# A change to a kernel

A Trainium2 kernel in raw Bass. Each change is traced through the code before it is run; then its result is given, and at the end why.

## The inputs

From the reference program:

~~~python
kernel_name = 'mk_decoder_preln_d1_seqx_r4_12dfd0'
~~~

The reference program's inputs, by name, type and shape:

~~~text
x: float32 [8, 256, 256]
ctx_1024: float32 [8, 256, 256]
mask_BxSxS2_bk1: bool [8, 256, 256]
L0_attn_W_K: float32 [16, 64, 256]
L0_attn_W_Q: float32 [16, 64, 256]
L0_attn_W_V: float32 [16, 64, 256]
L0_attn_W_O: float32 [256, 1024]
L0_xattn_wq: float32 [256, 256]
L0_xattn_bq: float32 [256]
L0_xattn_wk: float32 [256, 256]
L0_xattn_bk: float32 [256]
L0_xattn_wv: float32 [256, 256]
L0_xattn_bv: float32 [256]
L0_xattn_wo: float32 [256, 256]
L0_xattn_bo: float32 [256]
L0_ffn_router_w: float32 [8, 256]
L0_ffn_router_b: float32 [8]
L0_ffn_w1: float32 [8, 2048, 256]
L0_ffn_b1: float32 [8, 2048]
L0_ffn_w2: float32 [8, 256, 1024]
L0_ffn_b2: float32 [8, 256]
~~~

## The kernel

This version passes the check below. Parts that the changes do not touch are left out, as marked.

~~~python
from contextlib import ExitStack
import concourse.bass as bass
from concourse import mybir
F32 = mybir.dt.float32
BF16 = mybir.dt.bfloat16
I32 = mybir.dt.int32
U8 = mybir.dt.uint8
ALU = mybir.AluOpType
ACT = mybir.ActivationFunctionType
AX_X = mybir.AxisListType.X
P = 128
B, S, D = 8, 256, 256
T = S // P
KT = D // P
H, DH = 16, 64
PAIRS = H // 2
CDH = D // H
HPC = P // CDH
GROUP = 4
E, HID = 8, 1024
TOK = B * S
EPS = 1e-5
BIG = 1e30
XBIG = 1e20
REGION = TOK + P
NTILE = 2 * TOK // P + E - 1
NTAB = NTILE + 1
PAIRED = (NTILE - 3) // 2
L1_ORDER = (0, 2, 1, 3)
ROW = D + E + 1
U = 2 * H
S_RING, P_RING = 3, 8
T_RING = 4
QK_FILLS, FILLS = 8, 12
ROUTER_AT = {0: (0, 1), 1: (2,), 2: (3,), 7: (4, 5), 8: (6, 7), 9: (8, 9), 10: (10, 11), 11: (12, 13),
             12: (14, 15, 16), 14: (17, 18), 15: (19, 20), 16: (21, 22), 17: (23, 24), 18: (25, 26, 27)}
ROUTER_STEPS = 28
RSTD_AT, TURN_AT, EVAC_AT, LOGITS_AT, EXP_AT, RANK_AT = 0, 4, 4, 6, 13, 15
LAG_T, LAG_V = 4, 5
class Signal:
    def __init__(self, sem, per, off=0):
        self.sem, self.per, self.off = sem, per, off
    def at(self, b, n):
        return b * self.per + (n + self.off)
def build(nc, x, ctx_t, mask, wq, wk, wv, wo, cwq, cwk, cwv, cwo, cbq, cbk, cbv, cbo,
          rw, rb, w1, b1, w2, b2, out):
    stack = ExitStack()
    with stack:
        def sb(name, shape, dt=F32):
            return stack.enter_context(nc.sbuf_tensor(name, shape, dt))
        def sig(name, per, off=0):
            return Signal(stack.enter_context(nc.semaphore(name)), per, off)
        bank = [stack.enter_context(nc.psum_tensor(f"bank{i}", [P, 512], F32)) for i in range(8)]
        dispatched = nc.dram_tensor("dispatched", [E * REGION + P, ROW], F32).ap()
        w_qkv = sb("w_qkv", [P, 3, KT, H * DH])
        wo_sb = sb("wo_sb", [P, PAIRS, D])
        cw = sb("cw", [P, 4, KT, D])
        cbq_sb = sb("cbq_sb", [P, KT])
# ... lines 59 to 65 left out
        before = sb("before", [P, P], BF16)
# ... lines 67 to 72 left out
        x_in = sb("x_in", [P, T, D])
        x_norm = sb("x_norm", [P, T, D])
        x_norm_T = sb("x_norm_T", [P, KT, S])
        ctxT_in = sb("ctxT_in", [P, KT, S])
        mask_in = sb("mask_in", [P, T, S], U8)
        cmask = sb("cmask", [P, T, S])
        xn = sb("xn", [P, T, D])
        xnT = sb("xnT", [P, KT, S])
        q_pad = sb("q_pad", [P, PAIRS, 2, S])
        k_T = sb("k_T", [P, PAIRS, S])
        v_sb = sb("v_sb", [P, T, H * DH])
        z_T = sb("z_T", [P, PAIRS, S])
        x1 = sb("x1", [P, T, D])
        cq_T = sb("cq_T", [P, KT, S])
        cq_pad = sb("cq_pad", [P, KT, HPC, S])
# ... lines 88 to 163 left out
        xn_ready = [sig(f"xn{i}_ready", 1) for i in (1, 2, 3)]
# ... lines 165 to 167 left out
        q_evac = sig("q_evac", 8)
        kv_evac = sig("kv_evac", 8)
        scores_ready = sig("scores_ready", U)
        masked_ready = sig("masked_ready", U, 3)
# ... lines 172 to 178 left out
        o_evac = sig("o_evac", PAIRS + H // GROUP, 2)
        attn_out = sig("attn_out", 1)
        x1_done = sig("x1_done", 1)
# ... lines 182 to 208 left out
        table_chain = stack.enter_context(nc.semaphore("table_chain"))
# ... lines 210 to 227 left out
        NW = 15
        def evacs(u):
            return (u + 1) // 4, u + 1 - (u + 1) // 4
        def wait_evac(eng, b, u):
            if u % 4 == 3:
                eng.wait_ge(pt_evac_act.sem, pt_evac_act.at(b, evacs(u)[0]))
            else:
                eng.wait_ge(pt_evac_dve.sem, pt_evac_dve.at(b, evacs(u)[1]))
        def blocks(u):
            return 3 if u < H else 4
        def before_ring(u, ring):
            return u - ring + 1 if u % H >= ring else u - u % H
        def fill_bank(n):
            return bank[(n + 3) % 6] if n < QK_FILLS else bank[n - QK_FILLS]
        block = stack.enter_context(nc.Block())
        @block.sync
        def _(sp):
            sp.sem_inc(x2_free.sem, 1)
            sp.dma_start(x_norm[:], x[0]).then_inc(x_norm_loaded.sem, 16)
            for i, w in enumerate((wq, wk, wv)):
                sp.dma_start(w_qkv[:, i], w).then_inc(w_in.sem, 16)
            sp.dma_start(wo_sb[:], wo).then_inc(w_in.sem, 16)
            for i, w in enumerate((cwq, cwk, cwv, cwo)):
                sp.dma_start(cw[:, i], w).then_inc(w_in.sem, 16)
            sp.dma_start(cbq_sb[:], cbq).then_inc(w_in.sem, 16)
            sp.dma_start(cbk_sb[:], cbk).then_inc(w_in.sem, 16)
# ... lines 254 to 260 left out
            def load_w(e):
                slot = e % 2
                sp.dma_start(w1_ring[:, bass.ds(slot, 1), :], w1[bass.ds(e, 1)].rearrange("e p n -> p e n")).then_inc(w_loaded.sem, 16)
                sp.dma_start(w2_ring[:, bass.ds(slot, 1), :], w2[bass.ds(e, 1)].rearrange("e p n -> p e n")).then_inc(w_loaded.sem, 16)
                sp.dma_start(b2_ring[:, bass.ds(slot, 1), :],
                             b2[bass.ds(e, 1), :].rearrange("e n -> () e n").broadcast_to((P, 1, D))).then_inc(w_loaded.sem, 16)
            def load_b1(e):
                sp.dma_start(b1_ring[:, bass.ds(e % 2, 1), :],
                             b1[bass.ds(e, 1), :].rearrange("e n -> () e n").broadcast_to((P, 1, 2 * HID))).then_inc(b1_loaded.sem, 16)
            def came(e):
                sp.wait_ge(w_loaded.sem, w_loaded.at(e, 48))
                sp.sem_inc(passed.sem, 1)
                sp.wait_ge(b1_loaded.sem, b1_loaded.at(e, 16))
                sp.sem_inc(passed.sem, 1)
# ... lines 275 to 277 left out
            load_w(0)
            def batch(b, last=False):
                if not last:
                    sp.wait_ge(turned[0].sem, turned[0].at(b, 1))
                    sp.dma_start(x_norm[:], x[b + 1]).then_inc(x_norm_loaded.sem, 16)
                    sp.wait_ge(x1_done.sem, x1_done.at(b, 1))
                    sp.dma_start(x_in[:], x[b + 1]).then_inc(x_loaded.sem, 16)
                    sp.wait_ge(ckv_done.sem, ckv_done.at(b, 2))
                    sp.dma_start(ctxT_in[:], ctx_t[b + 1]).then_inc(ctx_loaded.sem, 16)
                sp.wait_ge(cq_evac.sem, cq_evac.at(b, 2))
                for h8 in range(HPC):
                    r = slice(h8 * CDH, (h8 + 1) * CDH)
                    sp.dma_start(cq_pad[r, :, h8, :], cq_T[r, :, :]).then_inc(cq_spread.sem, 16)
                if not last:
                    sp.wait_ge(cmask_ready.sem, cmask_ready.at(b, 1))
                    sp.dma_start(mask_in[:], mask[b + 1]).then_inc(mask_loaded.sem, 16)
                sp.wait_ge(x2_ready.sem, x2_ready.at(b, 1))
                sp.dma_start(out[bass.ds(b * S, S), :].rearrange("(t p) d -> p t d", p=P), x2[:]).then_inc(x2_stored.sem, 16)
                sp.wait_ge(x2_stored.sem, x2_stored.at(b, 16))
                sp.sem_inc(x2_free.sem, 1)
            with sp.Fori(0, B - 1) as b:
                batch(b)
            batch(B - 1, last=True)
            load_b1(0)
            came(0)
# ... lines 303 to 318 left out
        def _(pool):
# ... lines 320 to 352 left out
            def rsqrt(b, n):
                pool.wait_ge(var_ready[n - 1].sem, var_ready[n - 1].at(b, 1))
                g.tensor_tensor(rstd[:], ve[:], neg_half[:], ALU.pow).then_inc(rstd_ready[n - 1].sem, 1)
            def scatter(b):
                pool.wait_ge(rows_ready.sem, rows_ready.at(b, 1))
                pool.wait_ge(slots_ready.sem, slots_ready.at(b, 1))
                pool.sem_inc(passed.sem, 1)
                for k in range(2):
                    for t in range(T):
                        g.indirect_dma_start(dispatched[:, :], bass.IndirectOffsetOnAxis(ap=slot_i[:, k, t:t + 1], axis=0),
                                             rows[:, t, :], None).then_inc(scattered.sem, 16)
            def batch(b, first=False, last=False):
                for h in range(H):
                    k = h % P_RING
                    pool.wait_ge(recip_ready.sem, recip_ready.at(b, h + 1))
                    for t, cols in enumerate((slice(0, P), slice(P, 3 * P))):
                        ins = g.tensor_tensor(prob[:, k, cols], prob[:, k, cols],
                                              recip[:, k, t:t + 1].broadcast_to((P, (t + 1) * P)), ALU.mult)
                    ins.then_inc(norm_ready.sem, 1)
                    if h == RSTD_AT and not first:
                        rsqrt(b - 1, 3)
                if not last:
                    rsqrt(b + 1, 1)
                if not first:
                    scatter(b - 1)
                rsqrt(b, 2)
                pool.wait_ge(xn_ready[1].sem, xn_ready[1].at(b, 1))
                for t in range(T):
                    ins = g.tensor_tensor(x1[:, t], x1[:, t], cbo_sb[:], ALU.add)
                ins.then_inc(x1b_done.sem, 1)
                pool.wait_ge(mask_loaded.sem, mask_loaded.at(b, 16))
                pool.sem_inc(passed.sem, 1)
                g.tensor_scalar(cmask[:], mask_in[:], XBIG, None, ALU.mult).then_inc(cmask_ready.sem, 1)
                if not first:
                    pool.wait_ge(scattered.sem, scattered.at(b - 1, 64))
                    pool.sem_inc(rows_free.sem, 1)
# ... lines 389 to 397 left out
            def copy_tail(i, c):
                pool.wait_ge(xe_loaded[c % 2].sem, xe_loaded[c % 2].at(i, 16 * (c // 2 + 1)))
                g.tensor_copy(tails[:, bass.ds(i * 2 + c, 1), :].rearrange("p o n -> p (o n)").bitcast(I32),
                              xe[c % 2][:, D:ROW].bitcast(I32)).then_inc(tail_copied.sem, 1)
            def add_out(j, p, first=False):
                if not first:
                    pool.wait_ge(added.sem, added.at(j, 0))
                    pool.sem_inc(passed.sem, 1)
                pool.wait_ge(tail_copied.sem, tail_copied.at(j, 1))
                g.tensor_copy(ids[:], tails[:, bass.ds(j, 1), E:E + 1].rearrange("p o n -> p (o n)").bitcast(I32)).then_inc(ids_ready.sem, 1)
                pool.wait_ge(y2_ready.sem, y2_ready.at(j, 1))
                pool.sem_inc(passed.sem, 1)
                pool.wait_ge(ids_ready.sem, ids_ready.at(j, 1))
                pool.sem_inc(passed.sem, 1)
                g.indirect_dma_start(out[:, :], bass.IndirectOffsetOnAxis(ap=ids[:], axis=0),
                                     y2[p], None, compute_op=ALU.add).then_inc(added.sem, 16)
# ... lines 414 to 426 left out
        def _(act):
            a = nc.scalar
            act.sem_inc(o_evac.sem, 2)
            act.sem_inc(pt_evac_act.sem, 4)
            act.wait_ge(w_in.sem, 16 * NW)
            act.wait_ge(consts.sem, 21)
            def evac_xnT(b, n, src):
                act.wait_ge(turned[n - 1].sem, turned[n - 1].at(b, 1))
                dst = x_norm_T if n == 1 else xnT
                a.copy(dst[:].rearrange("p k s -> p (k s)"), src[:]).then_inc(xnT_ready[n - 1].sem, 1)
            def evac_q(b, f):
                act.wait_ge(fill_done.sem, fill_done.at(b, 2 * f + 1))
                src = fill_bank(2 * f)[:].rearrange("p (c s) -> p c s", c=2)
                for par in range(2):
                    r = slice(64 * par, 64 * par + 64)
                    a.mul(q_pad[r, 2 * f:2 * f + 2, par, :], src[r], -float(DH) ** -0.5).then_inc(q_evac.sem, 1)
            def exps(b, u):
                k = u % H % P_RING
                act.wait_ge(masked_ready.sem, masked_ready.at(b, u + 1))
                w = P if u < H else S
                for t in range(T):
                    lo = t * w
                    hi = lo + w if u >= H else (t + 1) * (t + 2) // 2 * P
                    pr = prob[:, k, lo:hi]
                    if u < H:
                        ins = a.activation(pr, pr, ACT.Exp, bias=nmax[:, k, t:t + 1], scale=-1.0,
                                           accum_out=psum_[:, k, t:t + 1])
                    else:
                        ins = a.activation(pr, pr, ACT.Exp, bias=nmax[:, k, t:t + 1], scale=-1.0)
                ins.then_inc(exp_ready.sem, 1)
            def evac_pt(b, u):
                n = blocks(u) * P
                act.wait_ge(pt_ready.sem, pt_ready.at(b, u + 1))
                act.wait_ge(pv_done.sem, pv_done.at(b, before_ring(u, T_RING)))
                a.copy(prob_T[:, u % H % T_RING, 0:n], bank[4 + u % 2][:, 0:n]).then_inc(pt_evac_act.sem, 1)
            def heads(b, u0, router=False):
                for s in range(u0, u0 + H + LAG_V + 1):
                    if s < u0 + H:
                        exps(b, s)
                    if router and s == EVAC_AT:
                        evac_xnT(b - 1, 3, bank[3])
                    if router and s == EXP_AT:
                        exp_difference(b - 1)
                    u = s - LAG_T
                    if u0 <= u < u0 + H and u % 4 == 3:
                        evac_pt(b, u)
                    u = s - LAG_V - 1
                    if u >= u0 and u0 < H and u % 2 == 1:
                        act.wait_ge(pv_done.sem, pv_done.at(b, u + 1))
                        j = u // 2
                        a.copy(z_T[:, j], bank[6 + j % 2][:, 0:S]).then_inc(o_evac.sem, 1)
                    if u >= u0 and u0 >= H and u % GROUP == GROUP - 1:
                        act.wait_ge(pv_done.sem, pv_done.at(b, u + 1))
                        j = PAIRS + (u - H) // GROUP
                        a.copy(o_T[:, j - PAIRS], bank[6 + j % 2][:, 0:S]).then_inc(o_evac.sem, 1)
            def exp_difference(b):
                act.wait_ge(d_ready.sem, d_ready.at(b, 1))
                a.activation(e2[:], v2[:], ACT.Exp).then_inc(e2_ready.sem, 1)
            def batch(b, first=False, last=False):
                heads(b, 0, router=not first)
                for m in range(KT):
                    act.wait_ge(ckv_done.sem, ckv_done.at(b, 1))
                    a.activation(ck_T[:, m], bank[1][:, m * S:(m + 1) * S], ACT.Identity,
                                 bias=cbk_sb[:, m:m + 1]).then_inc(ck_evac.sem, 1)
                if not last:
                    evac_xnT(b + 1, 1, bank[7])
                    evac_q(b + 1, 0)
                evac_xnT(b, 2, bank[6])
                if not last:
                    for f in range(1, 4):
                        evac_q(b + 1, f)
                heads(b, H)
                evac_xnT(b, 4, bank[7])
            evac_xnT(0, 1, bank[7])
            for f in range(4):
                evac_q(0, f)
            batch(0, first=True)
            with act.Fori(1, B - 1) as b:
                batch(b)
            batch(B - 1, last=True)
            evac_xnT(B - 1, 3, bank[3])
            exp_difference(B - 1)
            act.wait_ge(tables.sem, 2)
# ... lines 510 to 514 left out
            def load_tile(i, c):
                j, p = i * 2 + c, c % 2
                r = act.value_load(tile_row[0:1, bass.ds(j, 1)], min_val=0, max_val=E * REGION)
                act.dma_start(xe[p], dispatched[bass.ds(r, P), :]).then_inc(xe_loaded[p].sem, 16)
            def front(j, p):
                act.wait_ge(xt_ready.sem, xt_ready.at(j, 1))
                act.wait_ge(l1_ready.sem, l1_ready.at(j, -4))
                a.copy(xe_T[p], bank[6][:, 0:KT * P]).then_inc(xt_evac.sem, 1)
            def silu(j, p, half):
                act.wait_ge(hb_ready.sem, hb_ready.at(j, 2 * half + 1))
                act.wait_ge(hid_ready.sem, hid_ready.at(j, -2 + half + 1))
                cols = slice(half * 512, (half + 1) * 512)
                a.activation(hsil[:, cols], hb[p][:, cols], ACT.Silu).then_inc(sil_ready.sem, 1)
            def back(j):
                act.wait_ge(tile_done.sem, tile_done.at(j, 0))
                for c in range(2):
                    act.wait_ge(ht_ready.sem, ht_ready.at(j, c + 1))
                    a.copy(hid_T[:, c * 512:(c + 1) * 512], bank[4 + c][:]).then_inc(ht_evac.sem, 1)
            def scale_y(j, p):
                e = act.value_load(tile_e[0:1, bass.ds(j, 1)], min_val=0, max_val=E - 1)
                act.wait_ge(y1_ready.sem, y1_ready.at(j, 1))
                act.wait_ge(tail_copied.sem, tail_copied.at(j, 1))
                act.wait_ge(ids_ready.sem, ids_ready.at(j, 0))
                w = x_norm_T[:].rearrange("p a b -> p (a b)")[:, bass.ds(j * (E + 1) + e, 1)]
                a.mul(y2[p], y1, w).then_inc(y2_ready.sem, 1)
            def step(i, c, next_=True, load=True):
                j, p = i * 2 + c, c % 2
                back(j - 1)
                silu(j, p, 0)
                if next_:
                    front(j + 1, 1 - p)
                silu(j, p, 1)
                if load:
                    act.wait_ge(tail_copied.sem, tail_copied.at(j, 2))
                    load_tile(i, c + 3)
                scale_y(j - 1, 1 - p)
# ... lines 551 to 569 left out
        def _(dve):
# ... lines 571 to 577 left out
            def stats(b, n, src):
                for t in range(T):
                    ins = v.bn_stats(st[:, t], src[:, t])
                ins.then_inc(ln_chain[n - 1].sem, 1)
            def aggregate(b, n):
                dve.wait_ge(ln_chain[n - 1].sem, ln_chain[n - 1].at(b, 1))
                dve.sem_inc(passed.sem, 1)
                for t in range(T):
                    ins = v.bn_aggr(mv[:, t], st[:, t])
                ins.then_inc(ln_chain[n - 1].sem, 1)
            def variance(b, n):
                dve.wait_ge(ln_chain[n - 1].sem, ln_chain[n - 1].at(b, 2))
                v.tensor_scalar(ve[:], mv[:, :, 1], EPS, None, ALU.add).then_inc(var_ready[n - 1].sem, 1)
            def normalise(b, n, src, dst):
                dve.wait_ge(rstd_ready[n - 1].sem, rstd_ready[n - 1].at(b, 1))
                for t in range(T):
                    ins = v.tensor_scalar(dst[:, t, 0:D], src[:, t], mv[:, t, 0:1], rstd[:, t:t + 1],
                                          ALU.subtract, ALU.mult)
                ins.then_inc(xn_ready[n - 1].sem, 1)
            def norm(b, n, src, dst):
                stats(b, n, src)
                aggregate(b, n)
                variance(b, n)
                normalise(b, n, src, dst)
            def evac_k(b, f):
                dve.wait_ge(fill_done.sem, fill_done.at(b, 2 * f + 2))
                v.tensor_copy(k_T[:, 2 * f:2 * f + 2].rearrange("p c s -> p (c s)"),
                              fill_bank(2 * f + 1)[:]).then_inc(kv_evac.sem, 1)
            def evac_v(b, f):
                t, half = divmod(f, 2)
                dve.wait_ge(fill_done.sem, fill_done.at(b, QK_FILLS + f + 1))
                v.tensor_copy(v_sb[:, t, half * 512:(half + 1) * 512], fill_bank(QK_FILLS + f)[:]).then_inc(kv_evac.sem, 1)
            def mask_max(b, u):
                k = u % H % P_RING
                dve.wait_ge(pt_ready.sem, pt_ready.at(b, before_ring(u, P_RING)))
                dve.wait_ge(scores_ready.sem, scores_ready.at(b, u + 1))
                dve.sem_inc(passed.sem, 1)
                for t in range(T):
                    if u < H:
                        cols, m = (slice(0, P), slice(P, 3 * P))[t], causal
                        ma = m[:, cols]
                    else:
                        cols = slice(t * S, (t + 1) * S)
                        ma = cmask[:, t]
                    ins = v.tensor_tensor_reduce(prob[:, k, cols], bank[u % H % S_RING][:, cols], ma, 1.0, 3e38,
                                                 ALU.add, ALU.min, nmax[:, k, t:t + 1])
                ins.then_inc(masked_ready.sem, 1)
            def spread(c):
                return c[:].rearrange("p (t e) -> p t e", e=1).broadcast_to((P, T, E))
            def router(b, k):
                rc = router_chain
                ranks = bank[3][:, 2 * E * T:4 * E * T].rearrange("p (a t e) -> p a t e", a=2, t=T)
# ... lines 630 to 646 left out
                elif k == 5:
                    v.tensor_reduce(v1[:], lg[:], AX_X, ALU.max).then_inc(rc.sem, 1)
                elif k == 6:
                    v.tensor_tensor(eq[:], lg[:], spread(v1), ALU.is_equal).then_inc(rc.sem, 1)
                elif k == 7:
                    v.tensor_tensor(eq[:], eq[:], rev[:], ALU.mult).then_inc(rc.sem, 1)
                elif k == 8:
                    v.tensor_reduce(mi[:], eq[:], AX_X, ALU.max).then_inc(rc.sem, 1)
                elif k == 9:
                    v.tensor_tensor(oh1[:], rev[:], spread(mi), ALU.is_equal).then_inc(rc.sem, 1)
                elif k == 10:
                    v.scalar_tensor_tensor(lg2[:], oh1[:], -3e38, lg[:], ALU.mult, ALU.add).then_inc(rc.sem, 1)
                elif k == 11:
                    v.tensor_reduce(v2[:], lg2[:], AX_X, ALU.max).then_inc(rc.sem, 1)
                elif k == 12:
                    v.tensor_tensor(eq[:], lg2[:], spread(v2), ALU.is_equal).then_inc(rc.sem, 1)
                elif k == 13:
                    v.tensor_tensor(eq[:], eq[:], rev[:], ALU.mult).then_inc(rc.sem, 1)
                elif k == 14:
                    v.tensor_reduce(mi[:], eq[:], AX_X, ALU.max).then_inc(rc.sem, 1)
                elif k == 15:
                    v.tensor_tensor(oh2[:], rev[:], spread(mi), ALU.is_equal).then_inc(rc.sem, 1)
# ... lines 669 to 693 left out
                elif k == 24:
                    v.tensor_tensor(run[:], ranks[:, 1, 1], run[:], ALU.add).then_inc(rank_used.sem, 1)
                    v.tensor_tensor(rank[:], rank[:], region0[:], ALU.add).then_inc(rc.sem, 1)
                elif k == 25:
                    v.tensor_tensor(wa[:], oh1[:], rank[:], ALU.mult)
                    v.tensor_tensor(eq[:], oh2[:], rank[:], ALU.mult).then_inc(rc.sem, 1)
                elif k == 26:
                    v.tensor_reduce(slotf[:, 0], wa[:], AX_X, ALU.add)
                    v.tensor_reduce(slotf[:, 1], eq[:], AX_X, ALU.add).then_inc(rc.sem, 1)
                elif k == 27:
                    v.tensor_copy(slot_i[:], slotf[:]).then_inc(slots_ready.sem, 1)
                    dve.sem_inc(rc.sem, 1)
            def heads(b, u0, with_router=False):
                for s in range(u0, u0 + H + LAG_T):
                    steps = ROUTER_AT.get(s, ()) if with_router else ()
                    if s < u0 + H:
                        mask_max(b, s)
                    for k in steps[:1]:
                        router(b - 1, k)
                    h = s - 1
                    if u0 == 0 and 0 <= h < H:
                        k = h % H % P_RING
                        dve.wait_ge(exp_ready.sem, exp_ready.at(b, h + 1))
                        v.reciprocal(recip[:, k], psum_[:, k]).then_inc(recip_ready.sem, 1)
                    u = s - LAG_T
                    if u0 <= u < u0 + H and u % 4 != 3:
                        n = blocks(u) * P
                        dve.wait_ge(pt_ready.sem, pt_ready.at(b, u + 1))
                        dve.wait_ge(pv_done.sem, pv_done.at(b, before_ring(u, T_RING)))
                        v.tensor_copy(prob_T[:, u % H % T_RING, 0:n], bank[4 + u % 2][:, 0:n]).then_inc(pt_evac_dve.sem, 1)
                    for k in steps[1:]:
                        router(b - 1, k)
            def batch(b, first=False, last=False):
                heads(b, 0, with_router=not first)
                if not last:
                    dve.wait_ge(x_norm_loaded.sem, x_norm_loaded.at(b + 1, 16))
                    dve.sem_inc(passed.sem, 1)
                    norm(b + 1, 1, x_norm, x_norm)
                dve.wait_ge(x_loaded.sem, x_loaded.at(b, 16))
                dve.wait_ge(attn_out.sem, attn_out.at(b, 1))
                v.tensor_tensor(x1[:].rearrange("p t d -> p (t d)"), bank[7][:],
                                x_in[:].rearrange("p t d -> p (t d)"), ALU.add).then_inc(x1_done.sem, 1)
                dve.wait_ge(x1_done.sem, x1_done.at(b, 1))
                dve.sem_inc(passed.sem, 1)
                norm(b, 2, x1, xn)
                dve.wait_ge(ckv_done.sem, ckv_done.at(b, 2))
                for t in range(T):
                    v.tensor_tensor(cv_sb[:, t, :, 0:CDH],
                                    bank[2][:, t * D:(t + 1) * D].rearrange("p (h c) -> p h c", c=CDH),
                                    cbv_sb[:].rearrange("p (h c) -> p h c", c=CDH), ALU.add).then_inc(cv_evac.sem, 1)
                if not last:
                    evac_k(b + 1, 0)
                dve.wait_ge(cq_done.sem, cq_done.at(b, 1))
                for m in range(KT):
                    v.tensor_scalar(cq_T[:, m], bank[0][:, m * S:(m + 1) * S], cbq_sb[:, m:m + 1],
                                    -float(CDH) ** -0.5, ALU.add, ALU.mult).then_inc(cq_evac.sem, 1)
                if not last:
                    for f in range(1, 4):
                        evac_k(b + 1, f)
                dve.wait_ge(cmask_ready.sem, cmask_ready.at(b, 1))
                heads(b, H)
                for t in range(T):
                    dve.wait_ge(ctx_tr.sem, ctx_tr.at(b, t + 1))
                    o = bank[4 + t][:].rearrange("p (h c) -> p h c", c=32)
                    v.reciprocal(crec[:, t], o[:, :, CDH]).then_inc(crec_ready.sem, 1)
                for t in range(T):
                    dve.wait_ge(crec_ready.sem, crec_ready.at(b, t + 1))
                    o = bank[4 + t][:].rearrange("p (h c) -> p h c", c=32)
                    rc = crec[:, t].rearrange("p (h c) -> p h c", c=1).broadcast_to((P, H, CDH))
                    ins = v.tensor_tensor(ctx_sb[:, t], o[:, :, 0:CDH], rc, ALU.mult)
                ins.then_inc(ctx_ready.sem, 1)
                if not last:
                    for f in range(4):
                        evac_v(b + 1, f)
                dve.wait_ge(cx_out.sem, cx_out.at(b, 1))
                dve.wait_ge(x1b_done.sem, x1b_done.at(b, 1))
                dve.wait_ge(x2_free.sem, x2_free.at(b, 0))
                v.tensor_tensor(x2[:].rearrange("p t d -> p (t d)"), bank[6][:],
                                x1[:].rearrange("p t d -> p (t d)"), ALU.add).then_inc(x2_ready.sem, 1)
                dve.wait_ge(x2_ready.sem, x2_ready.at(b, 1))
                dve.sem_inc(passed.sem, 1)
            dve.wait_ge(x_norm_loaded.sem, x_norm_loaded.at(0, 16))
            norm(0, 1, x_norm, x_norm)
            for f in range(4):
                evac_k(0, f)
            for f in range(4):
                evac_v(0, f)
            batch(0, first=True)
            with dve.Fori(1, B - 1) as b:
                batch(b)
            batch(B - 1, last=True)
            for k in range(ROUTER_STEPS):
                router(B - 1, k)
            table_steps = iter(range(1, 32))
            def step(ins):
                ins.then_inc(table_chain, 1)
                dve.wait_ge(table_chain, next(table_steps))
            dve.wait_ge(rank_used.sem, rank_used.at(B - 1, 1))
# ... lines 792 to 836 left out
            def bias_y(j):
                slot = dve.value_load(tile_slot[0:1, bass.ds(j, 1)], min_val=0, max_val=1)
                dve.wait_ge(tile_done.sem, tile_done.at(j, 1))
                dve.wait_ge(y2_ready.sem, y2_ready.at(j, 0))
                v.tensor_tensor(y1, bank[7][:, 0:D], b2_ring[:, bass.ds(slot, 1), :].rearrange("p o n -> p (o n)"),
                                ALU.add).then_inc(y1_ready.sem, 1)
# ... lines 843 to 850 left out
        def _(pe):
            t_ = nc.tensor
            pe.sem_inc(pt_ready.sem, P_RING)
            pe.sem_inc(pv_done.sem, T_RING)
            pe.sem_inc(tile_done.sem, 1)
            pe.wait_ge(w_in.sem, 16 * NW)
            pe.wait_ge(consts.sem, 21)
            def turn(b, n, src, dst):
                for k in range(KT):
                    for t in range(T):
                        ins = t_.transpose(dst[:, k * S + t * P:k * S + (t + 1) * P], src[:, t, k * P:(k + 1) * P], ident[:])
                ins.then_inc(turned[n - 1].sem, 1)
            def fill(b, n):
                if n >= 6:
                    o = {6: 0, 7: 1, 8: 3, 9: 4, 10: 5, 11: 6}[n]
                    if o % 2 == 0:
                        pe.wait_ge(q_evac.sem, q_evac.at(b, o + 2))
                    else:
                        pe.wait_ge(kv_evac.sem, kv_evac.at(b, (o + 1) // 2))
                bk = fill_bank(n)
                if n < QK_FILLS:
                    f, which = n // 2, n % 2
                    for c in range(2):
                        for k in range(KT):
                            ins = t_.matmul(bk[:, c * S:(c + 1) * S], w_qkv[:, which, k, (2 * f + c) * P:(2 * f + c + 1) * P],
                                            x_norm_T[:, k, :], start=k == 0, stop=k == KT - 1)
                else:
                    t, half = divmod(n - QK_FILLS, 2)
                    for k in range(KT):
                        ins = t_.matmul(bk[:], x_norm_T[:, k, t * P:(t + 1) * P], w_qkv[:, 2, k, half * 512:(half + 1) * 512],
                                        start=k == 0, stop=k == KT - 1)
                ins.then_inc(fill_done.sem, 1)
            def scores(b, u):
                bk = bank[u % H % S_RING]
                pe.wait_ge(masked_ready.sem, masked_ready.at(b, before_ring(u, S_RING)))
                if u < H:
                    m, par = divmod(u, 2)
                    t_.matmul(bk[:, 0:P], q_pad[:, m, par, 0:P], k_T[:, m, 0:P], start=True, stop=True)
                    t_.matmul(bk[:, P:3 * P], q_pad[:, m, par, P:S], k_T[:, m, :], start=True, stop=True).then_inc(scores_ready.sem, 1)
                else:
                    m, h8 = divmod(u - H, HPC)
                    for t in range(T):
                        ins = t_.matmul(bk[:, t * S:(t + 1) * S], cq_pad[:, m, h8, t * P:(t + 1) * P], ck_T[:, m, :], start=True, stop=True)
                    ins.then_inc(scores_ready.sem, 1)
            def probs_T(b, u):
                wait_evac(pe, b, u - 2)
                if u < H:
                    pe.wait_ge(norm_ready.sem, norm_ready.at(b, u + 1))
                else:
                    pe.wait_ge(exp_ready.sem, exp_ready.at(b, u + 1))
                for c in range(blocks(u)):
                    to = c if u < H else (c % 2) * 2 + c // 2
                    ins = t_.transpose(bank[4 + u % 2][:, to * P:(to + 1) * P], prob[:, u % H % P_RING, c * P:(c + 1) * P], ident[:])
                ins.then_inc(pt_ready.sem, 1)
            def times_v(b, u):
                wait_evac(pe, b, u - 1)
                wait_evac(pe, b, u)
                pT = [prob_T[:, h % H % T_RING] for h in (u - 1, u)]
                if u < H:
                    j = u // 2
                    pe.wait_ge(o_evac.sem, o_evac.at(b, j - 1))
                    o = [bank[6 + j % 2][64 * i:64 * i + 64] for i in range(2)]
                    for i, h in enumerate((u - 1, u)):
                        t_.matmul(o[i][:, 0:S], v_sb[:, 0, h * DH:(h + 1) * DH], pT[i][:, 0:S], start=True, stop=False)
                    for i, h in enumerate((u - 1, u)):
                        ins = t_.matmul(o[i][:, P:S], v_sb[:, 1, h * DH:(h + 1) * DH], pT[i][:, S:S + P], start=False, stop=True)
                else:
                    h = u - 1 - H
                    j, c = PAIRS + h // GROUP, h % GROUP
                    if c == 0:
                        pe.wait_ge(o_evac.sem, o_evac.at(b, j - 1))
                    o = [bank[6 + j % 2][32 * (c + i):32 * (c + i) + 32] for i in range(2)]
                    for k in range(T):
                        for i in range(2):
                            ins = t_.matmul(o[i][:, 0:S], cv_sb[:, k, h + i, :], pT[i][:, k * S:(k + 1) * S], start=k == 0, stop=k == T - 1)
                ins.then_inc(pv_done.sem, 2)
            def router_turn(b):
                pe.wait_ge(xn_ready[2].sem, xn_ready[2].at(b, 1))
                turn(b, 3, rows[:, :, 0:D], bank[3])
            def router_logits(b):
                pe.wait_ge(xnT_ready[2].sem, xnT_ready[2].at(b, 1))
                for t in range(T):
                    for k in range(KT):
                        ins = t_.matmul(bank[3][:, t * E:(t + 1) * E], xnT[:, k, t * P:(t + 1) * P], rw_sb[:, k, :],
                                        start=k == 0, stop=k == KT - 1)
                ins.then_inc(logits.sem, 1)
            def router_rank(b):
                pe.wait_ge(hot_ready.sem, hot_ready.at(b, 1))
                hot2 = hot[:].rearrange("p t e -> p (t e)")
                t_.matmul(bank[3][:, 2 * T * E:3 * T * E], before[:], hot2, start=True, stop=True)
                t_.matmul(bank[3][:, 3 * T * E:4 * T * E], ones[:], hot2, start=True, stop=True).then_inc(rank_ready.sem, 1)
            def heads(b, u0, router=False):
                for s in range(u0, u0 + H + LAG_V):
                    if s < u0 + H:
                        scores(b, s)
                    if router and s == TURN_AT:
                        router_turn(b - 1)
                    if router and s == LOGITS_AT:
                        router_logits(b - 1)
                    if router and s == RANK_AT:
                        router_rank(b - 1)
                    if u0 <= s - LAG_T < u0 + H:
                        probs_T(b, s - LAG_T)
                    if u0 <= s - LAG_V < u0 + H and (s - LAG_V) % 2 == 1:
                        times_v(b, s - LAG_V)
            def batch(b, first=False, last=False):
                pe.wait_ge(kv_evac.sem, kv_evac.at(b, 8))
                pe.wait_ge(x2_ready.sem, x2_ready.at(b, 0))
                heads(b, 0, router=not first)
                pe.wait_ge(o_evac.sem, o_evac.at(b, PAIRS))
                for t in range(T):
                    for m in range(PAIRS):
                        ins = t_.matmul(bank[7][:, t * D:(t + 1) * D], z_T[:, m, t * P:(t + 1) * P], wo_sb[:, m, :],
                                        start=m == 0, stop=m == PAIRS - 1)
                ins.then_inc(attn_out.sem, 1)
                pe.wait_ge(ctx_loaded.sem, ctx_loaded.at(b, 16))
                for m in range(KT):
                    for k in range(KT):
                        ins = t_.matmul(bank[1][:, m * S:(m + 1) * S], cw[:, 1, k, m * P:(m + 1) * P], ctxT_in[:, k, :],
                                        start=k == 0, stop=k == KT - 1)
                ins.then_inc(ckv_done.sem, 1)
                for t in range(T):
                    for k in range(KT):
                        ins = t_.matmul(bank[2][:, t * D:(t + 1) * D], ctxT_in[:, k, t * P:(t + 1) * P], cw[:, 2, k, :],
                                        start=k == 0, stop=k == KT - 1)
                ins.then_inc(ckv_done.sem, 1)
                if not last:
                    pe.wait_ge(xn_ready[0].sem, xn_ready[0].at(b + 1, 1))
                    pe.wait_ge(x1_done.sem, x1_done.at(b, 1))
                    turn(b + 1, 1, x_norm, bank[7])
                    pe.wait_ge(xnT_ready[0].sem, xnT_ready[0].at(b + 1, 1))
                    pe.wait_ge(rank_used.sem, rank_used.at(b, 0))
                    fill(b + 1, 0)
                pe.wait_ge(xn_ready[1].sem, xn_ready[1].at(b, 1))
                turn(b, 2, xn, bank[6])
                if not last:
                    fill(b + 1, 1)
                pe.wait_ge(xnT_ready[1].sem, xnT_ready[1].at(b, 1))
                for m in range(KT):
                    for k in range(KT):
                        ins = t_.matmul(bank[0][:, m * S:(m + 1) * S], cw[:, 0, k, m * P:(m + 1) * P], xnT[:, k, :],
                                        start=k == 0, stop=k == KT - 1)
                ins.then_inc(cq_done.sem, 1)
                if not last:
                    fill(b + 1, 2)
                pe.wait_ge(cq_evac.sem, cq_evac.at(b, 2))
                pe.wait_ge(ck_evac.sem, ck_evac.at(b, 2))
                pe.wait_ge(cv_evac.sem, cv_evac.at(b, 2))
                if not last:
                    for n in range(3, QK_FILLS):
                        fill(b + 1, n)
                    pe.wait_ge(q_evac.sem, q_evac.at(b + 1, 8))
                    pe.wait_ge(kv_evac.sem, kv_evac.at(b + 1, 4))
                pe.wait_ge(cq_spread.sem, cq_spread.at(b, 16 * HPC))
                heads(b, H)
                pe.wait_ge(o_evac.sem, o_evac.at(b, PAIRS + H // GROUP))
                for t in range(T):
                    for g in range(H // GROUP):
                        ins = t_.transpose(bank[4 + t][:, g * P:(g + 1) * P], o_T[:, g, t * P:(t + 1) * P], ident[:])
                    ins.then_inc(ctx_tr.sem, 1)
                if not last:
                    pe.wait_ge(masked_ready.sem, masked_ready.at(b, U))
                    fill(b + 1, 8)
                    fill(b + 1, 9)
                pe.wait_ge(ctx_ready.sem, ctx_ready.at(b, 1))
                turn(b, 4, ctx_sb[:].rearrange("p t h c -> p t (h c)"), bank[7])
                if not last:
                    fill(b + 1, 10)
                    fill(b + 1, 11)
                pe.wait_ge(xnT_ready[3].sem, xnT_ready[3].at(b, 1))
                for t in range(T):
                    for k in range(KT):
                        ins = t_.matmul(bank[6][:, t * D:(t + 1) * D], xnT[:, k, t * P:(t + 1) * P], cw[:, 3, k, :],
                                        start=k == 0, stop=k == KT - 1)
                ins.then_inc(cx_out.sem, 1)
            pe.wait_ge(xn_ready[0].sem, xn_ready[0].at(0, 1))
            turn(0, 1, x_norm, bank[7])
            pe.wait_ge(xnT_ready[0].sem, xnT_ready[0].at(0, 1))
            for n in range(FILLS):
                fill(0, n)
            batch(0, first=True)
            with pe.Fori(1, B - 1) as b:
                batch(b)
            batch(B - 1, last=True)
            router_turn(B - 1)
            router_logits(B - 1)
            router_rank(B - 1)
            pe.sem_inc(l1_ready.sem, 8)
            pe.sem_inc(ht_ready.sem, 4)
            pe.wait_ge(tables.sem, 2)
            def turn_x(i, c):
                j, p = i * 2 + c, c % 2
                pe.wait_ge(xe_loaded[p].sem, xe_loaded[p].at(i, 16 * (c // 2 + 1)))
                pe.wait_ge(xt_evac.sem, xt_evac.at(j, 0))
                for k in range(KT):
                    ins = t_.transpose(bank[6][:, k * P:(k + 1) * P], xe[p][:, k * P:(k + 1) * P], ident[:])
                ins.then_inc(xt_ready.sem, 1)
            def layer1(j, p, slot, n):
                c = L1_ORDER[n]
                pe.wait_ge(hb_ready.sem, hb_ready.at(j, -4 + n + 1))
                for k in range(KT):
                    ins = t_.matmul(bank[c][:], xe_T[p][:, k * P:(k + 1) * P],
                                    w1_ring[:, bass.ds(slot, 1), k * 2 * HID + c * 512:k * 2 * HID + (c + 1) * 512].rearrange("p o n -> p (o n)"),
                                    start=k == 0, stop=k == KT - 1)
                ins.then_inc(l1_ready.sem, 1)
            def turn_h(j, p):
                for c in range(2):
                    pe.wait_ge(hid_ready.sem, hid_ready.at(j, c + 1))
                    pe.wait_ge(ht_evac.sem, ht_evac.at(j, -2 + c + 1))
                    for q in range(4):
                        k = 4 * c + q
                        ins = t_.transpose(bank[4 + c][:, q * P:(q + 1) * P], hid[p][:, k * P:(k + 1) * P], ident[:])
                    ins.then_inc(ht_ready.sem, 1)
            def layer2(j):
                slot = pe.value_load(tile_slot[0:1, bass.ds(j, 1)], min_val=0, max_val=1)
                pe.wait_ge(y1_ready.sem, y1_ready.at(j, 0))
                for k in range(8):
                    if k % 4 == 0:
                        pe.wait_ge(ht_evac.sem, ht_evac.at(j, k // 4 + 1))
                    ins = t_.matmul(bank[7][:, 0:D], hid_T[:, k * P:(k + 1) * P],
                                    w2_ring[:, bass.ds(slot, 1), k * D:(k + 1) * D].rearrange("p o n -> p (o n)"),
                                    start=k == 0, stop=k == 7)
                ins.then_inc(tile_done.sem, 1)
# ... lines 1074 to 1098 left out
def kernel(**inputs):
# ... lines 1100 to 1104 left out
    def by_rows(w, lead=()):
        *_, r, n = w.shape
        w = w.reshape(*w.shape[:-2], r // 128, 128, n)
        return _np.ascontiguousarray(_np.swapaxes(w, -3, -2))
# ... lines 1109 to 1132 left out
    args = [nc.dram_tensor(f"in_{n}_dram", v.shape, _mybir.dt.from_np(v.dtype), kind="ExternalInput").ap()
            for n, v in arrays.items()]
    out = nc.dram_tensor("out_0_dram", (TOK + P, D), F32, kind="ExternalOutput").ap()
# ... lines 1136 to 1139 left out
~~~

## The check

Each version is built for the chip and then run in the instruction-level simulator with its race detector on. The run must end, and the outputs must be finite and agree with the reference within bounds. A version can fail by a data race, a semaphore race, a deadlock, NaN or inf, wrong values, a read of memory that it has not written, or a refusal by the build. The simulator fills memory that was never written with NaN and refuses most reads of bytes that still belong to an earlier tile.

## Change 1, to the kernel above

~~~diff
--- before.py
+++ after.py
@@ -32,11 +32,12 @@
 S_RING, P_RING = 3, 8
 T_RING = 4
 QK_FILLS, FILLS = 8, 12
+FILL_BANK = (3, 4, 5, 0, 1, 2, 3, 5, 0, 1, 3, 5)
 ROUTER_AT = {0: (0, 1), 1: (2,), 2: (3,), 7: (4, 5), 8: (6, 7), 9: (8, 9), 10: (10, 11), 11: (12, 13),
              12: (14, 15, 16), 14: (17, 18), 15: (19, 20), 16: (21, 22), 17: (23, 24), 18: (25, 26, 27)}
 ROUTER_STEPS = 28
 RSTD_AT, TURN_AT, EVAC_AT, LOGITS_AT, EXP_AT, RANK_AT = 0, 4, 4, 6, 13, 15
-LAG_T, LAG_V = 4, 5
+LAG_T, LAG_V = 3, 5
 class Signal:
     def __init__(self, sem, per, off=0):
         self.sem, self.per, self.off = sem, per, off
@@ -238,7 +239,7 @@
         def before_ring(u, ring):
             return u - ring + 1 if u % H >= ring else u - u % H
         def fill_bank(n):
-            return bank[(n + 3) % 6] if n < QK_FILLS else bank[n - QK_FILLS]
+            return bank[FILL_BANK[n]]
         block = stack.enter_context(nc.Block())
         @block.sync
         def _(sp):
@@ -484,14 +485,15 @@
                 a.activation(e2[:], v2[:], ACT.Exp).then_inc(e2_ready.sem, 1)
             def batch(b, first=False, last=False):
                 heads(b, 0, router=not first)
+                if not last:
+                    evac_xnT(b + 1, 1, bank[6])
                 for m in range(KT):
                     act.wait_ge(ckv_done.sem, ckv_done.at(b, 1))
                     a.activation(ck_T[:, m], bank[1][:, m * S:(m + 1) * S], ACT.Identity,
                                  bias=cbk_sb[:, m:m + 1]).then_inc(ck_evac.sem, 1)
                 if not last:
-                    evac_xnT(b + 1, 1, bank[7])
                     evac_q(b + 1, 0)
-                evac_xnT(b, 2, bank[6])
+                evac_xnT(b, 2, bank[7])
                 if not last:
                     for f in range(1, 4):
                         evac_q(b + 1, f)
@@ -703,11 +705,15 @@
                 elif k == 27:
                     v.tensor_copy(slot_i[:], slotf[:]).then_inc(slots_ready.sem, 1)
                     dve.sem_inc(rc.sem, 1)
-            def heads(b, u0, with_router=False):
+            def heads(b, u0, with_router=False, last=False):
                 for s in range(u0, u0 + H + LAG_T):
                     steps = ROUTER_AT.get(s, ()) if with_router else ()
                     if s < u0 + H:
                         mask_max(b, s)
+                    if s == 2:
+                        evac_v(b, 3)
+                    if u0 == H and s == H + 2 and not last:
+                        evac_k(b + 1, 3)
                     for k in steps[:1]:
                         router(b - 1, k)
                     h = s - 1
@@ -731,7 +737,7 @@
                     norm(b + 1, 1, x_norm, x_norm)
                 dve.wait_ge(x_loaded.sem, x_loaded.at(b, 16))
                 dve.wait_ge(attn_out.sem, attn_out.at(b, 1))
-                v.tensor_tensor(x1[:].rearrange("p t d -> p (t d)"), bank[7][:],
+                v.tensor_tensor(x1[:].rearrange("p t d -> p (t d)"), bank[0][:],
                                 x_in[:].rearrange("p t d -> p (t d)"), ALU.add).then_inc(x1_done.sem, 1)
                 dve.wait_ge(x1_done.sem, x1_done.at(b, 1))
                 dve.sem_inc(passed.sem, 1)
@@ -748,10 +754,12 @@
                     v.tensor_scalar(cq_T[:, m], bank[0][:, m * S:(m + 1) * S], cbq_sb[:, m:m + 1],
                                     -float(CDH) ** -0.5, ALU.add, ALU.mult).then_inc(cq_evac.sem, 1)
                 if not last:
-                    for f in range(1, 4):
+                    for f in range(1, 3):
                         evac_k(b + 1, f)
                 dve.wait_ge(cmask_ready.sem, cmask_ready.at(b, 1))
-                heads(b, H)
+                heads(b, H, last=last)
+                if not last:
+                    evac_v(b + 1, 0)
                 for t in range(T):
                     dve.wait_ge(ctx_tr.sem, ctx_tr.at(b, t + 1))
                     o = bank[4 + t][:].rearrange("p (h c) -> p h c", c=32)
@@ -763,8 +771,8 @@
                     ins = v.tensor_tensor(ctx_sb[:, t], o[:, :, 0:CDH], rc, ALU.mult)
                 ins.then_inc(ctx_ready.sem, 1)
                 if not last:
-                    for f in range(4):
-                        evac_v(b + 1, f)
+                    evac_v(b + 1, 1)
+                    evac_v(b + 1, 2)
                 dve.wait_ge(cx_out.sem, cx_out.at(b, 1))
                 dve.wait_ge(x1b_done.sem, x1b_done.at(b, 1))
                 dve.wait_ge(x2_free.sem, x2_free.at(b, 0))
@@ -776,7 +784,7 @@
             norm(0, 1, x_norm, x_norm)
             for f in range(4):
                 evac_k(0, f)
-            for f in range(4):
+            for f in range(3):
                 evac_v(0, f)
             batch(0, first=True)
             with dve.Fori(1, B - 1) as b:
@@ -862,7 +870,7 @@
                 ins.then_inc(turned[n - 1].sem, 1)
             def fill(b, n):
                 if n >= 6:
-                    o = {6: 0, 7: 1, 8: 3, 9: 4, 10: 5, 11: 6}[n]
+                    o = max(m for m in range(n) if FILL_BANK[m] == FILL_BANK[n])
                     if o % 2 == 0:
                         pe.wait_ge(q_evac.sem, q_evac.at(b, o + 2))
                     else:
@@ -939,10 +947,18 @@
                 hot2 = hot[:].rearrange("p t e -> p (t e)")
                 t_.matmul(bank[3][:, 2 * T * E:3 * T * E], before[:], hot2, start=True, stop=True)
                 t_.matmul(bank[3][:, 3 * T * E:4 * T * E], ones[:], hot2, start=True, stop=True).then_inc(rank_ready.sem, 1)
-            def heads(b, u0, router=False):
+            def heads(b, u0, router=False, last=False):
                 for s in range(u0, u0 + H + LAG_V):
                     if s < u0 + H:
                         scores(b, s)
+                    if s == 1:
+                        fill(b, 11)
+                    if u0 == H and s == H + 1 and not last:
+                        fill(b + 1, 7)
+                    if s == LAG_T:
+                        pe.wait_ge(kv_evac.sem, kv_evac.at(b, 8))
+                    if u0 == H and s == H + LAG_T and not last:
+                        pe.wait_ge(kv_evac.sem, kv_evac.at(b + 1, 4))
                     if router and s == TURN_AT:
                         router_turn(b - 1)
                     if router and s == LOGITS_AT:
@@ -954,15 +970,20 @@
                     if u0 <= s - LAG_V < u0 + H and (s - LAG_V) % 2 == 1:
                         times_v(b, s - LAG_V)
             def batch(b, first=False, last=False):
-                pe.wait_ge(kv_evac.sem, kv_evac.at(b, 8))
+                pe.wait_ge(q_evac.sem, q_evac.at(b, 8))
+                pe.wait_ge(kv_evac.sem, kv_evac.at(b, 6))
                 pe.wait_ge(x2_ready.sem, x2_ready.at(b, 0))
                 heads(b, 0, router=not first)
-                pe.wait_ge(o_evac.sem, o_evac.at(b, PAIRS))
                 for t in range(T):
                     for m in range(PAIRS):
-                        ins = t_.matmul(bank[7][:, t * D:(t + 1) * D], z_T[:, m, t * P:(t + 1) * P], wo_sb[:, m, :],
+                        if t == 0 and m % (PAIRS - 1) == 0:
+                            pe.wait_ge(o_evac.sem, o_evac.at(b, PAIRS - 1 if m == 0 else PAIRS))
+                        ins = t_.matmul(bank[0][:, t * D:(t + 1) * D], z_T[:, m, t * P:(t + 1) * P], wo_sb[:, m, :],
                                         start=m == 0, stop=m == PAIRS - 1)
                 ins.then_inc(attn_out.sem, 1)
+                if not last:
+                    pe.wait_ge(xn_ready[0].sem, xn_ready[0].at(b + 1, 1))
+                    turn(b + 1, 1, x_norm, bank[6])
                 pe.wait_ge(ctx_loaded.sem, ctx_loaded.at(b, 16))
                 for m in range(KT):
                     for k in range(KT):
@@ -975,14 +996,11 @@
                                         start=k == 0, stop=k == KT - 1)
                 ins.then_inc(ckv_done.sem, 1)
                 if not last:
-                    pe.wait_ge(xn_ready[0].sem, xn_ready[0].at(b + 1, 1))
-                    pe.wait_ge(x1_done.sem, x1_done.at(b, 1))
-                    turn(b + 1, 1, x_norm, bank[7])
                     pe.wait_ge(xnT_ready[0].sem, xnT_ready[0].at(b + 1, 1))
                     pe.wait_ge(rank_used.sem, rank_used.at(b, 0))
                     fill(b + 1, 0)
                 pe.wait_ge(xn_ready[1].sem, xn_ready[1].at(b, 1))
-                turn(b, 2, xn, bank[6])
+                turn(b, 2, xn, bank[7])
                 if not last:
                     fill(b + 1, 1)
                 pe.wait_ge(xnT_ready[1].sem, xnT_ready[1].at(b, 1))
@@ -997,26 +1015,26 @@
                 pe.wait_ge(ck_evac.sem, ck_evac.at(b, 2))
                 pe.wait_ge(cv_evac.sem, cv_evac.at(b, 2))
                 if not last:
-                    for n in range(3, QK_FILLS):
+                    for n in range(3, 7):
                         fill(b + 1, n)
-                    pe.wait_ge(q_evac.sem, q_evac.at(b + 1, 8))
-                    pe.wait_ge(kv_evac.sem, kv_evac.at(b + 1, 4))
+                    pe.wait_ge(q_evac.sem, q_evac.at(b + 1, 6))
+                    pe.wait_ge(kv_evac.sem, kv_evac.at(b + 1, 3))
                 pe.wait_ge(cq_spread.sem, cq_spread.at(b, 16 * HPC))
-                heads(b, H)
+                heads(b, H, last=last)
+                if not last:
+                    pe.wait_ge(masked_ready.sem, masked_ready.at(b, U))
+                    fill(b + 1, 8)
                 pe.wait_ge(o_evac.sem, o_evac.at(b, PAIRS + H // GROUP))
                 for t in range(T):
                     for g in range(H // GROUP):
                         ins = t_.transpose(bank[4 + t][:, g * P:(g + 1) * P], o_T[:, g, t * P:(t + 1) * P], ident[:])
                     ins.then_inc(ctx_tr.sem, 1)
                 if not last:
-                    pe.wait_ge(masked_ready.sem, masked_ready.at(b, U))
-                    fill(b + 1, 8)
                     fill(b + 1, 9)
                 pe.wait_ge(ctx_ready.sem, ctx_ready.at(b, 1))
                 turn(b, 4, ctx_sb[:].rearrange("p t h c -> p t (h c)"), bank[7])
                 if not last:
                     fill(b + 1, 10)
-                    fill(b + 1, 11)
                 pe.wait_ge(xnT_ready[3].sem, xnT_ready[3].at(b, 1))
                 for t in range(T):
                     for k in range(KT):
@@ -1026,7 +1044,7 @@
             pe.wait_ge(xn_ready[0].sem, xn_ready[0].at(0, 1))
             turn(0, 1, x_norm, bank[7])
             pe.wait_ge(xnT_ready[0].sem, xnT_ready[0].at(0, 1))
-            for n in range(FILLS):
+            for n in range(FILLS - 1):
                 fill(0, n)
             batch(0, first=True)
             with pe.Fori(1, B - 1) as b:
~~~

### Trace

1. The diff, hunk by hunk.
- `FILL_BANK` maps fills 0..11 to banks 3,4,5,0,1,2,3,5,0,1,3,5. The old map gave fill 7 bank 4, fill 10 bank 2 and fill 11 bank 3. `LAG_T` goes from 4 to 3.
- ACT: the norm-1 evacuation now reads bank 6 and runs before `ck_T`; the norm-2 evacuation reads bank 7.
- DVE: `evac_v(b, 3)` moves to s == 2 of the next self heads, and `evac_k(b + 1, 3)` to s == H+2. `evac_v(b+1,0)` comes before the `ctx_tr` waits. x1 reads bank 0.
- PE: `fill` computes `o`. `fill(b,11)` is at s == 1, `fill(b+1,7)` at s == H+1, with `kv_evac` waits at s == 3 and s == H+3. Attention output goes to bank 0 with a split `o_evac` wait. The turns swap banks, and the `x1_done` wait goes. Fill 8 moves before the context transposes. The prologue issues 11 fills.

2. Counts. DVE evacuates k0, k1, k2, k3, v0, v1, v2, v3 in that order, so `kv_evac` at (b,6) covers v1 and (b,8) covers v3. For batch 0 the prologue gives 4 + 3 = 7, and the s == 2 call adds the eighth. In the middle batches k0..k2 come before the cross heads, k3 inside, v0..v2 after, v3 in the next self heads: again 8. The last batch still runs `evac_v(b,3)` and `fill(b,11)`, since neither tests `last`. `s == 1` and `s == 2` cannot match in cross heads, where s starts at 16.

3. The computed `o`: n=6 gives 0 (`q_evac` 2); n=7 gives 2 (`q_evac` 4); n=8 gives 3 (`kv_evac` 2); n=9 gives 4 (`q_evac` 6); n=10 gives 6 (`q_evac` 8); n=11 gives 7 (`kv_evac` 4). Each names the evacuation of the fill that last held the bank.

4. Is bank 5 free for fill 11 at s == 1? After fill 7 it holds cross heads' odd transposes and then context transposes for t=1. `times_v` waits for both evacuations of each pair, and `ctx_ready`, awaited before turn 4, follows the DVE reads of banks 4 and 5. Its next use is `probs_T(b,1)` at s = 1+3 = 4. PE passes `kv_evac.at(b, 8)` at s == 3, before that. Closed.

5. Bank 5 for fill 7 at s = 17: `q_evac` 4 covers fill 2. The next writer is `probs_T(b,17)` at s=20, behind `kv_evac.at(b + 1, 4)` at s=19. Bank 4 is written by `probs_T(b,16)` at s=19; it held fill 1, evacuated at kv 1, and PE waited for kv 3.

6. Could these waits lock? PE s=1 issues fill 11, then scores(2) at s=2. DVE s=2 takes `mask_max(2)`, then `evac_v(b,3)`, which needs fill count 12, already issued. PE at s=3 issues scores(3), needing only masked 1, then waits for kv 8. DVE reaches it. The cross case has the same shape: fill 7 at 17, DVE at 18, PE wait at 19 after scores(19), which needs only masked 17. No cycle.

7. `LAG_T` = 3. `probs_T(u)` at PE s=u+3 waits for norm(u); Pool gets recip(u) from DVE s=u+1. DVE evacuates u at s=u+3 with `before_ring(u, 4)` = u-3. For u=6 that means three heads of PV, hence `times_v(3)` at PE s=8, before DVE s=9 needs scores(9). That call needs evac(3), made by ACT at s=6 after `probs_T(3)` at PE s=6. For u=7, ACT s=10 needs pv 4, the same `times_v(3)`. In cross heads `probs_T` waits for exp(u), three steps earlier. `times_v(5)` at PE s=10 needs copy j=0, at ACT s=7. No cycle.

8. Does shortening the DVE loop drop a router step? `range(0, 19)` still includes 18, the last key of `ROUTER_AT`. Router steps are partly left out. The printed PE points stay ahead of their readers: logits at PE 6 for DVE 7, rank at PE 15 for the last steps. PE s=15 waits for `hot_ready`, and its setter is not printed; the verdict does not rest on it.

9. Bank 3: fill 10 is evacuated as v2, count 7. The router turn at s=4 comes after PE's kv 8 at s=3. Fill 0 waits for `rank_used`; fill 6 for q 2; fill 10 for q 8. Fill 6 may be unevacuated on entering cross heads (PE waits only for q 6), but those heads use banks 0,1,2,4,5,6,7.

10. Start of self heads: banks 0 and 1 hold fills 8 and 9, covered by kv 6. Bank 2 last held cross scores, masked at U, or in batch 0 fill 5, covered by kv 6. Scores need all of q_pad and k_T: q 8 and kv 6 cover them. Only v_sb t=1, upper half is missing; it is first read after kv 8.

11. Attention output in bank 0: scores(15) used it, as 15%3 = 0. PE's `probs_T(15)` waited for norm 16, which follows recip(15) on DVE, after `mask_max(15)`. So DVE's read is done. For z_T, the m=0 wait asks for copies 0..6 and the m=7 wait for copy 7. The t=1 group comes later on the queue. T*D = 512 columns fill exactly one bank, and its two groups run one after the other.

12. The `x1_done` wait is removed; who protects bank 0? The next bank 0 write is the cq matmul, after `xn_ready[1]` and `xnT_ready[1]`, both downstream of DVE's x1 and its completion wait. Bank 6 for turn 1: its last reader was z copy j=6, covered by o_evac PAIRS. Bank 7 for turn 2: copy j=7, likewise. Cross `times_v` reuses them after both xnT waits.

13. x_norm_T is overwritten by ACT after `turned[0]` for b+1. Fill 11 of b lies earlier on PE, and the Trainium skill's TensorE page says matmuls complete in program order, so the reads are over. v_sb and k_T for the next batch are written only after fills placed behind the old batch's readers.

14. The ACT order matches PE: turn 1, ckv, then fill 0. PE's turn needs DVE norm 1, which precedes x1 on DVE and needs Pool's rsqrt after its heads and the x_norm load, which waits only for `turned[0]` of b, already passed. PE has already issued attn_out. No cycle.

15. Tail: fill 8 waits for masked U and kv 2; DVE's v0 then needs fill count 9, issued before ctx_tr. Fill 9 precedes `ctx_ready`, and DVE reads it after ctx_sb. Fill 10 follows turn 4. Counts 10 and 11 match v1 and v2. In the prologue, fills 8 to 10 wait for kv 2, q 6 and q 8, all independent of later PE work.

16. Weighing. No fault stands. The riskiest new access is fill 11 in bank 5 inside the self heads, with its late v_sb write. The `kv_evac.at(b, 8)` wait at `s == LAG_T` closes it. The remaining doubt is in the router lines left out. The forecast is a pass.

Verdict before the run: it passes the check (chance of passing: 88 in 100).

### Result

The version passed the check.

## Why change 1 passed

A near version deadlocked:

~~~text
DeadlockException: Deadlock detected!
simulate(): machine quiescent with 25 timeline(s) still parked — deadlock:
  Core 0: PE waits for ACT, ACT waits for PE.
  The program has branches, so an instruction said to be still to come may never run.
  Core 0: PE is stuck at I-3638 (Matmult, kernel.py:883): q_evac (Sem128) is 8 and must be >= 12. ACT I-803 (Activation, kernel.py:443) would add 1, but comes 7 instructions after I-790, where ACT is stuck; 15 more instructions would add to it.
  Core 0: ACT is stuck at I-790 (EventSemaphore, just before kernel.py:462): pt_ready (Sem1
~~~

From that version to this one:

~~~diff
--- before.py
+++ after.py
@@ -713,5 +713,5 @@
                     if s == 2:
                         evac_v(b, 3)
-                    if s == H + 2 and not last:
+                    if u0 == H and s == H + 2 and not last:
                         evac_k(b + 1, 3)
                     for k in steps[:1]:
@@ -954,9 +954,9 @@
                     if s == 1:
                         fill(b, 11)
-                    if s == H + 1 and not last:
+                    if u0 == H and s == H + 1 and not last:
                         fill(b + 1, 7)
                     if s == LAG_T:
                         pe.wait_ge(kv_evac.sem, kv_evac.at(b, 8))
-                    if s == H + LAG_T and not last:
+                    if u0 == H and s == H + LAG_T and not last:
                         pe.wait_ge(kv_evac.sem, kv_evac.at(b + 1, 4))
                     if router and s == TURN_AT:
~~~

The place most easily broken is the guard on the calls moved into `heads`. One body serves self heads (`u0` = 0) and cross heads (`u0` = 16). PE runs `range(u0, u0 + H + LAG_V)`, so its self pass covers s = 0..20, which contains `H + 1` = 17 and `H + LAG_T` = 19. DVE's self pass covers 0..18 and contains `H + 2` = 18. Both self calls leave `last` False. Only `u0 == H` keeps the next batch's work out of the self pass.

The near version lacked it. In batch 0's self pass, `fill(b + 1, 7)` at s = 17 waits for `q_evac.at(b + 1, o + 2)` with o = 2, which is 8 + 4 = 12. The message shows exactly that: `q_evac` is 8 and must reach 12. ACT supplies the rest only in `evac_q(b + 1, ...)`, after its own self heads. There it is stuck on `pt_ready`, likely in `evac_pt` for head 15, whose `probs_T` PE would issue at s = 18. Hence PE and ACT wait for each other. DVE's unguarded `evac_k(b + 1, 3)` would likewise have asked for fill 7 too early (not run alone).

The deciding rule comes from the code's loop ranges and in-order queues, and the message confirms it.

On a chip. No chip run of this version is shown, and a pass in the simulator leaves that open.

The trace in hindsight. The forecast was right, but no step closed the main risk. Step 2 tests only one direction, that `s == 1` and `s == 2` cannot match in cross heads; that is true. The other direction, 17, 18 and 19 falling inside the self passes, is never tested, and `u0 == H` is never quoted. Steps 5 and 6 assume those calls run only in cross heads.

Step 6 is right that scores(19) needs only masked 17: `before_ring(19, 3)` = 19 - 3 + 1 = 17, the first cross head. Step 10 is false for batch 0 in "Only v_sb t=1, upper half is missing": `kv_evac` 6 covers k0..k3, v0 and v1, so v2, the lower half of t=1, may be missing too. In later batches the `x2_ready.at(b, 0)` wait covers v2, since DVE evacuates it before that x2. No fault follows in batch 0, since `v_sb` is first read in `times_v(b, 1)` at s = 6, after kv 8.

The counts in steps 2 and 3 and the bank 5 order in steps 4 and 5 recount correctly. The pass settles, for the simulator, the doubt about unseen router lines in step 8 and about `hot_ready`.

To carry over. When work is moved into a loop body shared by two passes, list each pass's full range, drain steps included, and check that every `s ==` test matches only in the intended pass; here the self pass runs beyond `H`.
